# A change to a kernel

A Trainium2 kernel in raw Bass. Each change is traced through the code before it is run; then its result is given, and at the end why.

## The inputs

From the reference program:

~~~python
kernel_name = 'mk_vit_tower_d1_tok_img1024_r4_cdf952'
~~~

The reference program's inputs, by name, type and shape:

~~~text
x: float32 [16, 3, 256, 256]
L0_tok_scharr: float32 [2, 1, 3, 3]
L0_attn_W_dq: float32 [256, 64]
L0_attn_W_uq: float32 [64, 256]
L0_attn_W_dkv: float32 [256, 64]
L0_attn_W_uk: float32 [64, 256]
L0_attn_W_uv: float32 [64, 256]
L0_attn_W_o: float32 [256, 256]
L0_ffn_weight: float32 [256, 256]
~~~

## The kernel

This version passes the check below. Parts that the changes do not touch are left out, as marked.

~~~python
import concourse.bass as bass
from concourse import mybir
from contextlib import ExitStack
F32 = mybir.dt.float32
BF16 = mybir.dt.bfloat16
ALU = mybir.AluOpType
ACT = mybir.ActivationFunctionType
AX = mybir.AxisListType
P = 128
IMAGES = 16
CH = 3
S = 256
D = 256
T = S // P
DC = 64
H = 16
DK = D // H
GRAY = (0.2989, 0.587, 0.114)
EPS = 1e-5
TAPS = 3
FILTERS = 2
RB = 32
NB = S // RB
RI = RB + TAPS - 1
KC = TAPS * RI
FOOT = TAPS * RB
ROW_LOADS = TAPS + RI - RB
W2 = D + 2
PARTS = 3
SLOTS = 2 * PARTS
SLOTS_OF_PART = (slice(0, 5, 4), slice(1, 6, 4), slice(2, 4))
PRODUCTS = 6
FROM_Q = ((0, 0), (1, 0), (0, 2))
FROM_K = ((4, 1), (4, 1), (3, 1))
OPERAND_LOADS = len(FROM_Q) + len(FROM_K)
KQ = PRODUCTS * DK
KM = KQ + PARTS
G = 4
NG = H // G
HALF = H // T
VW = 32
NQ = S // VW
MASK = -3.0e38
SCALE = DK ** -0.5
FIRST = -4
LAST = IMAGES + 2
H_RING = 5
V_RING = 4
ST_RING = 3
ON_VECTOR = 2
BY_SCALAR = 5
def live(n):
    return 0 <= n < IMAGES
def upto(n):
    return min(max(n + 1, 0), IMAGES)
def head_of(g, i):
    return (g // 2) * HALF + g % 2 + 2 * i
def need(engine, semaphore, count):
    if count > 0:
        engine.wait_ge(semaphore, count)
def build(nc, x, scharr, w_dq, w_uq, w_dkv, w_uk, w_uv, w_o, w_ffn, out):
    gray_dram = nc.dram_tensor("gray_padded", [IMAGES, S + 2, W2], F32, kind="Internal").ap()
    parts_dram = nc.dram_tensor("qk_parts", [IMAGES, SLOTS, T, P, S], BF16, kind="Internal").ap()
    with ExitStack() as ctx:
        def sb(name, shape, dt=F32):
            return ctx.enter_context(nc.sbuf_tensor(name, shape, dt))
        def sem(name):
            return ctx.enter_context(nc.semaphore(name))
# ... lines 69 to 78 left out
        w_out = sb("w_out", [P, T, D])
        w_sign = sb("w_sign", [P, T, D])
# ... lines 81 to 94 left out
        h_ring = sb("h_ring", [P, H_RING, T, D])
# ... lines 96 to 117 left out
        a_t = sb("a_t", [P, 2, T, S])
        y = sb("y", [P, 2, T, D])
        stats2 = sb("stats2", [P, T, 6])
# ... lines 121 to 125 left out
        yn = sb("yn", [P, T, D])
        yn_t = sb("yn_t", [P, T, S])
        z = sb("z", [P, 2, T, D])
        bank = ctx.enter_context(nc.psum_tensor("bank", [P, 8, 512], F32))
        ps_hi = bank[:, 0:2, :].rearrange("p b (h s) -> p (b h) s", s=S)
        ps_edge = bank[:, 0:2, :].rearrange("p t (f w) -> p t f w", f=FILTERS)
        ps_edge2 = bank[:, 3:5, :].rearrange("p t (f w) -> p t f w", f=FILTERS)
        ps_lo = bank[:, 2, :].rearrange("p (h s) -> p h s", s=P)
        ps_k0 = bank[:, 3:5, :].rearrange("p b (h s) -> p (b h) s", s=S)
        ps_k1 = bank[:, 5, :].rearrange("p (h s) -> p h s", s=P)
        ps_mt = bank[:, 5, :].bitcast(BF16)
        ps_o = bank[:, 6, 0:S]
        ps_yt = bank[:, 6, :].rearrange("p (c s) -> p c s", c=T)
        ps_xt = bank[:, 6, :].rearrange("p (c s) -> p c s", c=T)
        ps_c = bank[:, 6, 0:S]
        ps_v = bank[:, 7, :].rearrange("p (t d) -> p t d", t=T)
        ps_z = bank[:, 7, :].rearrange("p (t d) -> p t d", t=T)
        ps_y = bank[:, 7, :].rearrange("p (t d) -> p t d", t=T)
        ps_qk = [bank[:, 7 - i, :].rearrange("p (t s) -> p t s", t=T) for i in range(2)]
        ps_w = bank[:, 7, :].rearrange("p (c o) -> p c o", c=T)
        taps_in = sem("taps_in")
        taps_ready = sem("taps_ready")
        ones_drawn = sem("ones_drawn")
        ones_in = sem("ones_in")
        ffn_in = sem("ffn_in")
        up_in = sem("up_in")
        weights_in = sem("weights_in")
        cleared = sem("cleared")
        out_in = sem("out_in")
        zeroed = sem("zeroed")
        edges_out = sem("edges_out")
        warmed = sem("warmed")
        drawn = sem("drawn")
        bordered = sem("bordered")
        band_step = sem("band_step")
# ... lines 161 to 174 left out
        z_out = [sem(f"z_out{s}") for s in range(2)]
# ... lines 176 to 205 left out
        max_hi_done = sem("max_hi_done")
        max_lo_done = sem("max_lo_done")
        cut = [sem(f"cut{i}") for i in range(4)]
        mt_done = sem("mt_done")
        mt_copied = sem("mt_copied")
        k0_done = sem("k0_done")
        k1_done = sem("k1_done")
        capped = sem("capped")
        exp0_done = sem("exp0_done")
        exp1_done = sem("exp1_done")
        o_done = sem("o_done")
        o_turned = sem("o_turned")
        recip_done = sem("recip_done")
        attn_done = sem("attn_done")
        at_done = sem("at_done")
        proj_done = sem("proj_done")
        y_done = sem("y_done")
        stats2_done = sem("stats2_done")
        mv2_done = sem("mv2_done")
        var2_done = sem("var2_done")
        less2_done = sem("less2_done")
        rstd2_done = sem("rstd2_done")
        shift2_done = sem("shift2_done")
        yn_done = sem("yn_done")
        yt_done = sem("yt_done")
        yt_copied = sem("yt_copied")
        ffn_done = sem("ffn_done")
        z_done = sem("z_done")
        block = ctx.enter_context(nc.Block())
        @block.sync
        def _(sp):
            def load_x(n):
                need(sp, gray_done, upto(n - 2))
                sp.dma_start(x_sb[:, n % 2, :, :, :],
                             x[n:n + 1].rearrange("a c (t p) w -> p (a c) t w", p=P)
                             ).then_inc(x_in[n % 2], 16)
            def store_gray(n):
                need(sp, gray_done, n + 1)
                if n < 2:
                    sp.wait_ge(bordered, 1)
                sp.dma_start(gray_dram[n:n + 1, 1:S + 1, :].rearrange("a (t p) w -> p (a t) w", p=P),
                             gray[:, n % 2, :, :]).then_inc(gray_out[n % 2], 16)
            def load_rows(n):
                image = n * ((S + 2) * W2)
                need(sp, filters_done, T * upto(n - 2))
                need(sp, gray_out[n % 2], 16 * (n // 2 + 1))
                if n < 2:
                    sp.wait_ge(edges_out, 32)
                for dx in range(TAPS):
                    sp.dma_start(rows[dx * RB:(dx + 1) * RB, n % 2, :, :],
                                 bass.AP(gray_dram.tensor, image + dx, [[W2, RB], [RB * W2, NB], [1, D]])
                                 ).then_inc(rows_in[n % 2], 16)
                for r in range(RI - RB):
                    sp.dma_start(rows[FOOT + r * TAPS:FOOT + (r + 1) * TAPS, n % 2, :, :],
                                 bass.AP(gray_dram.tensor, image + (RB + r) * W2,
                                         [[1, TAPS], [RB * W2, NB], [1, D]])
                                 ).then_inc(rows_in[n % 2], 16)
            def store_slots(n, slots, done):
                sp.dma_start(parts_dram[n:n + 1, slots].rearrange("a c t p s -> p (a c t) s"),
                             parts[:, n % 2, slots, :, :].rearrange("p c t s -> p (c t) s")).then_inc(done, 16)
            def store_parts(n):
                sp.wait_ge(part1_done, n + 1)
                for slots in (slice(0, 2), slice(4, 6)):
                    store_slots(n, slots, parts_out[n % 2])
            def store_third(n):
                sp.wait_ge(part2_done, n + 1)
                store_slots(n, SLOTS_OF_PART[2], third_out[n % 2])
            def load_operands(n, hf):
                slot = T * P * S
                sp.wait_ge(parts_out[n % 2], 2 * 16 * (n // 2 + 1))
                need(sp, k1_done, NG * (n - ST_RING + 1))
                for j in range(len(FROM_Q)):
                    if j == 2:
                        sp.wait_ge(third_out[n % 2], 16 * (n // 2 + 1))
                    for st, (first, stride) in ((q_st, FROM_Q[j]), (k_st, FROM_K[j])):
                        sp.dma_start(st[j * 2 * DK:(j + 1) * 2 * DK, n % ST_RING, hf, :, :],
                                     bass.AP(parts_dram.tensor, (n * SLOTS + first) * slot + hf * P * S,
                                             [[HALF * S, DK], [stride * slot, 2], [1, HALF * S]])
                                     ).then_inc(st_in[n % ST_RING][hf], 16)
            def store_z(n):
                need(sp, z_done, n + 1)
                sp.dma_start(out[n:n + 1].rearrange("a (t p) d -> p (a t) d", p=P),
                             z[:, n % 2, :, :]).then_inc(z_out[n % 2], 16)
            def load_taps():
                sp.dma_start(taps_row[:, :, :, :].rearrange("p f y x -> p (f y x)"),
                             bass.AP(scharr.tensor, scharr.offset, [[0, FOOT], [1, FILTERS * TAPS * TAPS]])
                             ).then_inc(taps_in, 16)
                for r in range(RI - RB):
                    sp.dma_start(taps[FOOT + r * TAPS:FOOT + (r + 1) * TAPS, :, :].unsqueeze(3),
                                 bass.AP(scharr.tensor, scharr.offset,
                                         [[1, TAPS], [TAPS * TAPS, FILTERS], [TAPS, TAPS], [1, 1]]),
                                 allow_slow_non_contiguous=True).then_inc(taps_in, 16)
            def load_outputs():
                sp.dma_start(raw_w[:, :, :], w_ffn.rearrange("(t p) i -> p t i", p=P)).then_inc(ffn_in, 16)
                sp.dma_start(w_out[:, :, :], w_o.rearrange("(t p) n -> p t n", p=P)).then_inc(out_in, 16)
            load_x(0)
            load_taps()
            sp.wait_ge(zeroed, 1)
            for row in (0, S + 1):
                sp.dma_start(gray_dram[:, row, :], zeros[:, :]).then_inc(edges_out, 16)
            load_x(1)
            store_gray(0)
# ... lines 308 to 332 left out
                if live(i + 1):
                    store_third(i + 1)
                if i == 1:
                    load_rows(4)
                if live(i + 1):
                    load_operands(i + 1, 0)
                    load_operands(i + 1, 1)
                if live(i + 5):
                    load_x(i + 5)
                if live(i + 4):
                    store_gray(i + 4)
                if live(i - 3):
                    store_z(i - 3)
                if live(i + 4):
                    load_rows(i + 4)
            for s in range(2):
                sp.wait_ge(z_out[s], 16 * IMAGES // 2)
        @block.gpsimd
        def _(pool):
            def draw_diagonals():
                for dx in range(TAPS):
                    if dx:
                        pool.wait_ge(drawn, dx)
                    part = diag[dx * RB:(dx + 1) * RB]
                    pool.affine_select(out=part, in_=part, compare_op=ALU.not_equal, fill=1.0,
                                       base=0, pattern=[[-1, TAPS], [-1, RB]],
                                       channel_multiplier=1).then_inc(drawn, 1)
                for dx in range(TAPS):
                    pool.wait_ge(drawn, TAPS + dx)
                    foot = diag[FOOT:P]
                    pool.affine_select(out=foot, in_=foot, compare_op=ALU.not_equal, fill=1.0,
                                       base=TAPS * RB - dx, pattern=[[-TAPS, TAPS], [-TAPS, RB]],
                                       channel_multiplier=1).then_inc(drawn, 1)
                pool.wait_ge(drawn, 2 * TAPS)
            def draw_masks():
                pool.wait_ge(cleared, 7)
                for m in (ident, ident_bf):
                    pool.affine_select(out=m[:, :], in_=m[:, :], compare_op=ALU.not_equal, fill=1.0, base=0,
                                       pattern=[[-1, P]], channel_multiplier=1).then_inc(drawn, 1)
                pool.affine_select(out=mask_qk[:, :, :], in_=mask_qk[:, :, :], compare_op=ALU.is_ge, fill=MASK,
                                   base=0, pattern=[[0, G], [-1, P]], channel_multiplier=1).then_inc(drawn, 1)
                pool.affine_select(out=mask_kq[:, :, :], in_=mask_kq[:, :, :], compare_op=ALU.is_ge, fill=MASK,
                                   base=0, pattern=[[0, 2], [1, P]], channel_multiplier=-1).then_inc(drawn, 1)
                pool.affine_select(out=cap_kq[:, :], in_=cap_kq[:, :], compare_op=ALU.is_ge, fill=MASK,
                                   base=0, pattern=[[1, P]], channel_multiplier=-1).then_inc(drawn, 1)
            def sum_edges(n):
                pool.wait_ge(abs_done, T * (n + 1))
                need(pool, y_done, upto(n - H_RING))
                need(pool, xn_done, T * upto(n - H_RING))
                pool.tensor_tensor(h_ring[:, n % H_RING, :, :], edge[:, :, 0, :], edge[:, :, 1, :],
                                   ALU.add).then_inc(h_done, 1)
            def root_x(n):
                pool.wait_ge(var_done, n + 1)
                pool.tensor_tensor(rstd[:, :], var[:, :], power[:, :], ALU.pow).then_inc(rstd_done, 1)
            def scale_x(n):
                pool.wait_ge(mv_done, T * (n + 1))
                need(pool, xn_done, T * n)
                pool.tensor_scalar(var[:, :], mv[:, :, 1], EPS, None, ALU.add).then_inc(var_done, 1)
                pool.tensor_scalar(less[:, :], mv[:, :, 0], -1.0, None, ALU.mult).then_inc(less_done, 1)
                pool.wait_ge(var_done, n + 1)
                pool.tensor_tensor(rstd[:, :], var[:, :], power[:, :], ALU.pow).then_inc(rstd_done, 1)
                pool.wait_ge(rstd_done, n + 1)
                pool.wait_ge(less_done, n + 1 - ON_VECTOR)
                pool.tensor_tensor(shift[:, :], less[:, :], rstd[:, :], ALU.mult).then_inc(shift_done, 1)
            def scale_y(n):
                pool.wait_ge(mv2_done, T * (n + 1))
                need(pool, yn_done, T * n)
                pool.tensor_scalar(var2[:, :], mv2[:, :, 1], EPS, None, ALU.add).then_inc(var2_done, 1)
                pool.tensor_scalar(less2[:, :], mv2[:, :, 0], -1.0, None, ALU.mult).then_inc(less2_done, 1)
                pool.wait_ge(var2_done, n + 1)
                pool.tensor_tensor(rstd2[:, :], var2[:, :], power[:, :], ALU.pow).then_inc(rstd2_done, 1)
                pool.wait_ge(rstd2_done, n + 1)
                pool.wait_ge(less2_done, n + 1)
                pool.tensor_tensor(shift2[:, :], less2[:, :], rstd2[:, :], ALU.mult).then_inc(shift2_done, 1)
            def third_part(n):
                pool.wait_ge(part1_done, n + 1)
                pool.tensor_tensor(parts[:, n % 2, SLOTS_OF_PART[2], :, :], rest[:, :, :, :],
                                   parts[:, n % 2, SLOTS_OF_PART[1], :, :],
                                   ALU.subtract).then_inc(part2_done, 1)
            def cut_max(n, hf):
                k = 2 * n + hf + 1
                half = top[:, :, hf, :, :].rearrange("p t i x -> p t (i x)")
                pool.wait_ge(max_hi_done, NG * n + 2 * hf + 2)
                pool.wait_ge(max_lo_done, NG * n + 2 * hf + 2)
                need(pool, mt_done, k - 1)
                pool.tensor_copy(top_parts[:, :, 0, :], half).then_inc(cut[0], 1)
# ... lines 419 to 426 left out
            def rest_of_gray(n):
                g = gray[:, n % 2, :, 1:D + 1]
                k = (CH - 1) * (n - BY_SCALAR)
                pool.wait_ge(red_done, n + 1)
                pool.wait_ge(scaled, k + 1)
                pool.tensor_tensor(g, x_sb[:, n % 2, 1, :, :], g, ALU.add).then_inc(green_done, 1)
                pool.wait_ge(scaled, k + 2)
                pool.wait_ge(green_done, n + 1)
                pool.tensor_tensor(g, x_sb[:, n % 2, 2, :, :], g, ALU.add).then_inc(gray_done, 1)
            def normalize(n, c):
                k = T * n + c + 1
                pool.wait_ge(recip_done, k)
                need(pool, at_done, k - T)
                pool.tensor_tensor(attn[:, c, :, :, :].rearrange("p q x d -> p x q d"), u[:, c, :, :, 0:DK],
                                   recip[:, c, :, :].unsqueeze(3).to_broadcast([P, 2, NQ, DK]),
                                   ALU.mult).then_inc(attn_done, 1)
# ... lines 443 to 484 left out
        def _(act):
            def load_projections():
                act.dma_start(w_c[:, :, 0:DC], w_dq.rearrange("(t p) c -> p t c", p=P)).then_inc(weights_in, 16)
                act.dma_start(w_c[:, :, DC:2 * DC], w_dkv.rearrange("(t p) c -> p t c", p=P)
                             ).then_inc(weights_in, 16)
                act.dma_start(raw_qk[0:DC, :], w_uq).then_inc(up_in, 16)
                act.dma_start(raw_qk[DC:2 * DC, :], w_uk).then_inc(up_in, 16)
                act.dma_start(w_v[DC:2 * DC, :], w_uv).then_inc(weights_in, 16)
            def set_ones():
                act.wait_ge(ones_drawn, 1)
                for s in range(ST_RING):
                    act.dma_start(k_st[KQ:KM, s, :, :, :].rearrange("p t h s -> p (t h s)"),
                                 ones[:, :]).then_inc(ones_in, 16)
            def first_gray(n):
                act.wait_ge(x_in[n % 2], 16 * (n // 2 + 1))
                need(act, gray_out[n % 2], 16 * (n // 2))
                nc.scalar.activation(gray[:, n % 2, :, 1:D + 1], x_sb[:, n % 2, 0, :, :],
                                     ACT.Copy, scale=GRAY[0]).then_inc(red_done, 1)
            def scale_colors(n):
                first_gray(n)
                for c in range(1, CH):
                    nc.scalar.activation(x_sb[:, n % 2, c, :, :], x_sb[:, n % 2, c, :, :],
                                         ACT.Copy, scale=GRAY[c]).then_inc(scaled, 1)
            def both_edges(n):
                need(act, h_done, n)
                for t in range(T):
                    act.wait_ge(filters_done, T * n + t + 1)
                    nc.scalar.activation(edge[:, t, :, :], (ps_edge2 if n == 2 else ps_edge)[:, t, :, :], ACT.Abs).then_inc(abs_done, 1)
            def normalize_x(n):
                act.wait_ge(shift_done, n + 1)
                need(act, xt_done, n)
                for t in range(T):
                    nc.scalar.activation(xn[:, t, :], h_ring[:, n % H_RING, t, :], ACT.Identity,
                                         bias=shift[:, t:t + 1], scale=rstd[:, t:t + 1]).then_inc(xn_done, 1)
            def copy_xt(n):
                act.wait_ge(xt_done, n + 1)
                need(act, c_done, n)
                nc.scalar.copy(xn_t[:, :, :], ps_xt).then_inc(xt_copied, 1)
            def copy_c(n):
                act.wait_ge(c_done, n + 1)
                need(act, v_done, n)
                nc.scalar.copy(c_t[:, :], ps_c).then_inc(c_copied, 1)
            def first_part(n):
                need(act, parts_out[n % 2], 2 * 16 * (n // 2))
                need(act, third_out[n % 2], 16 * (n // 2))
                act.wait_ge(qk_done, n + 1)
                for i in (1, 0):
                    nc.scalar.copy(parts[:, n % 2, 4 * i, :, :], ps_qk[i]).then_inc(part0_done, 1)
            def second_part_halves(n):
                for k, i in enumerate((1, 0)):
                    act.wait_ge(rest_done, 2 * n + k + 1)
                    nc.scalar.copy(parts[:, n % 2, 1 + 4 * i, :, :], rest[:, i, :, :]
                                   ).then_inc(part1_done if k else key_part1_done, 1)
            def second_part(n):
                act.wait_ge(rest_done, 2 * (n + 1))
                nc.scalar.copy(parts[:, n % 2, SLOTS_OF_PART[1], :, :], rest[:, :, :, :]).then_inc(part1_done, 1)
            def copy_v(n):
                act.wait_ge(v_done, n + 1)
                act.wait_ge(ones_set, 1)
                need(act, o_done, NG * upto(n - V_RING))
                nc.scalar.copy(v_ring[:, n % V_RING, :, :, 0:DK],
                               ps_v.rearrange("p t (h d) -> p t h d", d=DK)).then_inc(v_copied, 1)
            def copy_max_rows(n, hf):
                act.wait_ge(mt_done, 2 * n + hf + 1)
                need(act, row_in[0], 16 * (n + hf))
                need(act, row_in[1], 16 * n)
                nc.scalar.copy(top_rows[:, :], ps_mt[0:PARTS * HALF, 0:S]).then_inc(mt_copied, 1)
                act.wait_ge(mt_copied, 2 * n + hf + 1)
                act.dma_start(q_st[KQ:KM, n % ST_RING, hf, :, :], top_rows[:, :]).then_inc(row_in[hf], 16)
            def exp_first(n, g):
                at = NG * n + g
                act.wait_ge(k0_done, at + 1)
                need(act, o_done, at - NG + 1)
                nc.scalar.activation(probs[:, g, :, 0:S], ps_k0, ACT.Exp, scale=SCALE).then_inc(exp0_done, 1)
            def exp_second(n, g):
                at = NG * n + g
                act.wait_ge(capped, at + 1)
                nc.scalar.activation(probs[:, g, :, S:S + P], ps_k1, ACT.Exp, scale=SCALE).then_inc(exp1_done, 1)
            def normalize_y(n):
                act.wait_ge(shift2_done, n + 1)
                need(act, yt_done, n)
                for t in range(T):
                    nc.scalar.activation(yn[:, t, :], y[:, n % 2, t, :], ACT.Identity,
                                         bias=shift2[:, t:t + 1], scale=rstd2[:, t:t + 1]).then_inc(yn_done, 1)
            def copy_yt(n):
                act.wait_ge(yt_done, n + 1)
                need(act, ffn_done, n)
                nc.scalar.copy(yn_t[:, :, :], ps_yt).then_inc(yt_copied, 1)
            act.wait_ge(warmed, 1)
            nc.scalar.activation(first[:, :], first[:, :], ACT.Copy)
            act.wait_ge(bordered, 1)
            first_gray(0)
            first_gray(1)
            load_projections()
            set_ones()
            both_edges(0)
            normalize_x(0)
            first_gray(2)
            copy_xt(0)
            copy_c(0)
            first_gray(3)
            first_part(0)
            second_part_halves(0)
# ... lines 588 to 648 left out
        def _(dve):
            def make_band():
# ... lines 651 to 658 left out
                for f in range(FILTERS):
# ... lines 660 to 662 left out
                    for dy in range(1, TAPS):
                        dve.wait_ge(band_step, done)
                        nc.vector.scalar_tensor_tensor(band[0:KC, f, :], diag[0:KC, dy, :], taps[0:KC, f, dy:dy + 1],
                                                       band[0:KC, f, :], ALU.mult, ALU.add).then_inc(band_step, 1)
                        done += 1
                dve.wait_ge(band_step, done)
                nc.vector.tensor_scalar(band[0:KC, :, :], band[0:KC, :, :], 0.5, None,
                                        ALU.mult).then_inc(band_ready, 1)
            def make_up():
                dve.wait_ge(up_in, 2 * 16)
                nc.vector.tensor_copy(w_qk[:, :, :, :],
                                      raw_qk[:, :].rearrange("p (t h d) -> p t d h", t=T, d=DK)
                                      ).then_inc(up_ready, 1)
            def make_signs():
                dve.wait_ge(ffn_in, 16)
                nc.vector.tensor_scalar(above[:, :, :], raw_w[:, :, :], 0.0, None, ALU.is_gt).then_inc(compared, 1)
                dve.wait_ge(compared, 1)
                nc.vector.scalar_tensor_tensor(signs[:, :, :], raw_w[:, :, :], 0.0, above[:, :, :],
                                               ALU.is_lt, ALU.subtract).then_inc(signed, 1)
            def copy_signs():
                dve.wait_ge(turned, 1)
                nc.vector.tensor_scalar(w_sign[:, :, :], ps_w, -1.0, None, ALU.mult).then_inc(sign_ready, 1)
            def rest_of_gray(n):
                g = gray[:, n % 2, :, 1:D + 1]
                dve.wait_ge(red_done, n + 1)
                nc.vector.scalar_tensor_tensor(g, x_sb[:, n % 2, 1, :, :], GRAY[1], g,
                                               ALU.mult, ALU.add).then_inc(green_done, 1)
                dve.wait_ge(green_done, n + 1)
                nc.vector.scalar_tensor_tensor(g, x_sb[:, n % 2, 2, :, :], GRAY[2], g,
                                               ALU.mult, ALU.add).then_inc(gray_done, 1)
            def measure_h(n):
                dve.wait_ge(h_done, n + 1)
                for t in range(T):
                    nc.vector.bn_stats(stats[:, t, :], h_ring[:, n % H_RING, t, :]).then_inc(stats_done, 1)
                need(dve, shift_done, n)
                for t in range(T):
                    dve.wait_ge(stats_done, T * n + t + 1)
                    nc.vector.bn_aggr(mv[:, t, :], stats[:, t, :]).then_inc(mv_done, 1)
            def sum_and_scale(n):
                for t in range(T):
                    dve.wait_ge(abs_done, T * n + t + 1)
                    nc.vector.tensor_tensor(h_ring[:, n % H_RING, t, :], edge[:, t, 0, :], edge[:, t, 1, :],
                                            ALU.add).then_inc(h_done if t else top_h_done, 1)
                    dve.wait_ge(h_done if t else top_h_done, n + 1)
                    nc.vector.bn_stats(stats[:, t, :], h_ring[:, n % H_RING, t, :]).then_inc(stats_done, 1)
                need(dve, xn_done, T * n)
                for t in range(T):
                    dve.wait_ge(stats_done, T * n + t + 1)
                    nc.vector.bn_aggr(mv[:, t, :], stats[:, t, :]).then_inc(mv_done, 1)
                dve.wait_ge(mv_done, T * (n + 1))
                nc.vector.tensor_scalar(var[:, :], mv[:, :, 1], EPS, None, ALU.add).then_inc(var_done, 1)
                dve.wait_ge(rstd_done, n + 1)
                nc.vector.scalar_tensor_tensor(shift[:, :], mv[:, :, 0], -1.0, rstd[:, :],
                                               ALU.mult, ALU.mult).then_inc(shift_done, 1)
            def third_part_halves(n):
                for k, i in enumerate((1, 0)):
                    dve.wait_ge(part1_done if k else key_part1_done, n + 1)
                    nc.vector.tensor_tensor(parts[:, n % 2, 2 + i, :, :], rest[:, i, :, :],
                                            parts[:, n % 2, 1 + 4 * i, :, :], ALU.subtract
                                            ).then_inc(part2_done if k else key_part2_done, 1)
            def rest_of_parts(n):
                need(dve, part2_done, n)
                for k, i in enumerate((1, 0)):
                    dve.wait_ge(part0_done, 2 * n + k + 1)
                    nc.vector.tensor_tensor(rest[:, i, :, :], ps_qk[i], parts[:, n % 2, 4 * i, :, :],
                                            ALU.subtract).then_inc(rest_done, 1)
            def max_hi(n, g):
                if g % 2 == 0:
                    need(dve, cut[1], 2 * n - 1 + g // 2)
                dve.wait_ge(hi_done, NG * n + g + 1)
                nc.vector.tensor_reduce(top[:, 1, g // 2, :, g % 2], ps_hi, AX.X, ALU.max,
                                        negate=True).then_inc(max_hi_done, 1)
            def max_lo(n, g):
                dve.wait_ge(lo_done, NG * n + g + 1)
                nc.vector.tensor_reduce(top[:, 0, g // 2, :, g % 2], ps_lo, AX.X, ALU.max,
                                        negate=True).then_inc(max_lo_done, 1)
            def cap(n, g):
                dve.wait_ge(k1_done, NG * n + g + 1)
                nc.vector.tensor_tensor(ps_k1, ps_k1, cap_kq[:, :].unsqueeze(1).to_broadcast([P, G, P]),
                                        ALU.min).then_inc(capped, 1)
            def turn_values(n, g):
                c, x = g // 2, g % 2
                dve.wait_ge(o_done, NG * n + g + 1)
                need(dve, attn_done, T * (n - 1) + c + 1)
                nc.vector.transpose(u[:, c, x, :, :].rearrange("p q d -> p (q d)"), ps_o).then_inc(o_turned, 1)
            def invert(n, c):
                dve.wait_ge(o_turned, NG * n + 2 * c + 2)
                nc.vector.reciprocal(recip[:, c, :, :], u[:, c, :, :, DK]).then_inc(recip_done, 1)
            def turn_attn(n, c):
                dve.wait_ge(attn_done, T * n + c + 1)
                need(dve, proj_done, n - 1)
                nc.vector.transpose(a_t[:, n % 2, c, :],
                                    attn[:, c, :, :, :].rearrange("p q x d -> p (q x d)")).then_inc(at_done, 1)
            def add_y(n):
                dve.wait_ge(proj_done, n + 1)
                need(dve, yn_done, T * (n - 1))
                nc.vector.tensor_tensor(y[:, n % 2, :, :], ps_y, h_ring[:, n % H_RING, :, :],
                                        ALU.add).then_inc(y_done, 1)
            def measure_y(n):
                dve.wait_ge(y_done, n + 1)
                for t in range(T):
                    nc.vector.bn_stats(stats2[:, t, :], y[:, n % 2, t, :]).then_inc(stats2_done, 1)
                need(dve, shift2_done, n)
                for t in range(T):
                    dve.wait_ge(stats2_done, T * n + t + 1)
                    nc.vector.bn_aggr(mv2[:, t, :], stats2[:, t, :]).then_inc(mv2_done, 1)
            def add_z(n):
                dve.wait_ge(ffn_done, n + 1)
                need(dve, z_out[n % 2], 16 * (n // 2))
                nc.vector.tensor_tensor(z[:, n % 2, :, :], ps_z, y[:, n % 2, :, :], ALU.add).then_inc(z_done, 1)
            nc.vector.memset(first[:, :], 0.0).then_inc(warmed, 1)
            rest_of_gray(0)
            rest_of_gray(1)
            make_band()
            make_up()
            sum_and_scale(0)
            rest_of_gray(2)
            rest_of_gray(3)
            rest_of_parts(0)
            third_part_halves(0)
            sum_and_scale(1)
            rest_of_parts(1)
            third_part_halves(1)
            for i in range(LAST + 1):
# ... lines 787 to 802 left out
                if i == 1:
                    measure_h(3)
                    rest_of_parts(2)
                if live(i - 1) and i != 1:
                    turn_values(i - 1, 0)
                if live(i):
                    max_hi(i, 1)
                    max_lo(i, 1)
                if i == 1:
                    turn_values(0, 0)
                    rest_of_gray(4)
                if live(i - 2):
                    turn_attn(i - 2, 1)
                if i == 2:
                    make_signs()
                if live(i - 3):
                    add_z(i - 3)
                if live(i - 1):
                    cap(i - 1, 2)
                if live(i - 1):
                    turn_values(i - 1, 1)
                if live(i):
                    max_hi(i, 2)
                if i == 0:
                    measure_h(2)
                if i == 2:
                    copy_signs()
                if live(i - 1):
                    invert(i - 1, 0)
                if live(i):
                    max_lo(i, 2)
                if live(i - 2):
                    add_y(i - 2)
                if live(i - 1):
                    cap(i - 1, 3)
                if live(i - 1):
                    turn_values(i - 1, 2)
                if live(i):
                    max_hi(i, 3)
                if live(i - 2):
                    measure_y(i - 2)
                if live(i - 1):
                    turn_attn(i - 1, 0)
                if live(i):
                    max_lo(i, 3)
        @block.tensor
        def _(pe):
            two = G // 2
            def turn(dst, src, done):
                for c in range(T):
                    for t in range(T):
                        last = nc.tensor.transpose(dst[:, c, t * P:(t + 1) * P],
                                                   src[:, t, c * P:(c + 1) * P], ident[:, :])
                last.then_inc(done, 1)
            def product(dst, src_t, w, done):
                for t in range(T):
                    for c in range(T):
                        last = nc.tensor.matmul(dst[:, t, :], src_t[:, c, t * P:(t + 1) * P], w[:, c, :],
                                                start=(c == 0), stop=(c == T - 1))
                last.then_inc(done, 1)
            def filters(n):
                pe.wait_ge(rows_in[n % 2], ROW_LOADS * 16 * (n // 2 + 1))
                edges = ps_edge2 if n == 2 else ps_edge
                need(pe, max_hi_done, NG * upto(n - 3))
                need(pe, abs_done, T * n)
                for t in range(T):
                    for f in range(FILTERS):
                        for b in range(P // RB):
                            last = nc.tensor.matmul(edges[b * RB:(b + 1) * RB, t, f, :], band[0:KC, f, :],
                                                    rows[0:KC, n % 2, t * (P // RB) + b, :],
                                                    start=True, stop=True)
                    last.then_inc(filters_done, 1)
            def turn_x(n):
                pe.wait_ge(xn_done, T * (n + 1))
                need(pe, o_turned, NG * upto(n - 4) + (1 if live(n - 3) else 0) + (n == 3))
                need(pe, rest_done, 2 * n)
                need(pe, yt_copied, upto(n - 5))
                turn(ps_xt, xn, xt_done)
            def compress(n):
                pe.wait_ge(xt_copied, n + 1)
                need(pe, o_turned, NG * upto(n - 4) + (2 if live(n - 3) else 0))
                for c in range(T):
                    last = nc.tensor.matmul(ps_c, w_c[:, c, :], xn_t[:, c, :], start=(c == 0), stop=(c == T - 1))
                last.then_inc(c_done, 1)
            def expand_qk(n):
                pe.wait_ge(c_copied, n + 1)
                need(pe, o_turned, NG * upto(n - 4) + (3 if live(n - 3) else 0))
                need(pe, v_copied, upto(n - 1))
                need(pe, y_done, upto(n - 4))
                for t in range(T):
                    for i, low in ((0, 0), (1, DC)):
                        last = nc.tensor.matmul(ps_qk[i][:, t, :],
                                                w_qk[low:low + DC, t, :, :].rearrange("p d h -> p (d h)"),
                                                c_t[low:low + DC, :], start=True, stop=True)
                last.then_inc(qk_done, 1)
            def expand_v(n):
                pe.wait_ge(c_copied, n + 1)
                pe.wait_ge(rest_done, 2 * (n + 1))
                for t in range(T):
                    last = nc.tensor.matmul(ps_v[:, t, :], c_t[DC:2 * DC, t * P:(t + 1) * P], w_v[DC:2 * DC, :],
                                            start=True, stop=True)
                last.then_inc(v_done, 1)
            def hi_scores(n, g):
                q = q_st[0:KQ, n % ST_RING, g // 2, :, :]
# ... lines 907 to 912 left out
                for b in range(2):
# ... lines 914 to 917 left out
                    last = nc.tensor.matmul(ps_hi[:, b * two:(b + 1) * two, P:S], ident_bf[:, :],
                                            mask_qk[:, 0:two, :], start=False, stop=True,
                                            skip_group_check=True)
                last.then_inc(hi_done, 1)
            def lo_scores(n, g):
                q = q_st[0:KQ, n % ST_RING, g // 2, :, :]
                k = k_st[0:KQ, n % ST_RING, g // 2, :, :]
                need(pe, max_lo_done, NG * n + g)
                for i in range(G):
                    hh = g % 2 + 2 * i
                    nc.tensor.matmul(ps_lo[:, i, :], q[:, hh, 0:P], k[:, hh, 0:P],
                                     start=(i == 0), stop=False, skip_group_check=True)
                nc.tensor.matmul(ps_lo[:, :, :], ident_bf[:, :], mask_qk[:, :, :], start=False, stop=True,
                                 skip_group_check=True).then_inc(lo_done, 1)
            def key_scores_first(n, g):
                q = q_st[0:KM, n % ST_RING, g // 2, :, :]
                k = k_st[0:KM, n % ST_RING, g // 2, :, :]
                if g % 2 == 0:
                    pe.wait_ge(row_in[g // 2], 16 * (n + 1))
                if n == 0 and g == 0:
                    pe.wait_ge(abs_done, T * 3)
                need(pe, exp0_done, NG * n + g)
                for b in range(2):
                    for i in range(b * two, (b + 1) * two):
                        hh = g % 2 + 2 * i
                        nc.tensor.matmul(ps_k0[:, i, :], k[:, hh, 0:P], q[:, hh, :],
                                         start=(i == b * two), stop=False, skip_group_check=True)
                    last = nc.tensor.matmul(ps_k0[:, b * two:(b + 1) * two, 0:P], ident_bf[:, :],
                                            mask_kq[:, 0:two, :], start=False, stop=True,
                                            skip_group_check=True)
                last.then_inc(k0_done, 1)
            def key_scores_second(n, g):
                q = q_st[0:KM, n % ST_RING, g // 2, :, :]
                k = k_st[0:KM, n % ST_RING, g // 2, :, :]
                need(pe, exp1_done, NG * n + g)
                if g == 1:
                    need(pe, mt_copied, 2 * (n + 1))
                if g == 3:
                    need(pe, mt_copied, 2 * (n + 1) + (1 if live(n + 1) else 0))
                for i in range(G):
                    hh = g % 2 + 2 * i
                    last = nc.tensor.matmul(ps_k1[:, i, :], k[:, hh, P:S], q[:, hh, P:S],
                                            start=True, stop=True)
                last.then_inc(k1_done, 1)
            def values(n, g):
                at = NG * n + g
# ... lines 964 to 980 left out
                for i in range(G):
                    last = nc.tensor.matmul(ps_o[i * VW:(i + 1) * VW, P:S],
                                            v_ring[:, n % V_RING, 1, head_of(g, i), :],
                                            probs[:, g, i, S:S + P], start=False, stop=True,
                                            skip_group_check=True)
                last.then_inc(o_done, 1)
            def turn_max(n, hf):
                pe.wait_ge(cut[3], 2 * n + hf + 1)
                if hf:
                    need(pe, exp1_done, NG * n + 1)
                else:
                    need(pe, exp1_done, NG * upto(n - 2) + (3 if live(n - 1) else 0))
                need(pe, mt_copied, 2 * n + hf)
                for t in range(T):
                    last = nc.tensor.transpose(ps_mt[0:PARTS * HALF, t * P:(t + 1) * P],
                                               top_parts[:, t, :, :].rearrange("p c h -> p (c h)"),
                                               ident_bf[:, :])
                last.then_inc(mt_done, 1)
            def project(n):
                pe.wait_ge(at_done, T * (n + 1))
                need(pe, z_done, upto(n - 1))
                need(pe, v_copied, upto(n + 3))
                product(ps_y, a_t[:, n % 2, :, :], w_out, proj_done)
            def turn_y(n):
                pe.wait_ge(yn_done, T * (n + 1))
                need(pe, o_turned, NG * upto(n + 1))
                need(pe, rest_done, 2 * upto(n + 4))
                turn(ps_yt, yn, yt_done)
            def feed_forward(n):
                pe.wait_ge(yt_copied, n + 1)
                need(pe, v_copied, upto(n + 4))
                product(ps_z, yn_t, w_sign, ffn_done)
            def keep_warm(count):
                for _ in range(count):
                    nc.tensor.matmul(bank[:, 5, :], ident_bf[:, :], mask_qk[:, :, :], start=True, stop=True)
            pe.wait_ge(drawn, 2 * TAPS + 5)
            keep_warm(36)
            pe.wait_ge(band_ready, 1)
            for i in range(FIRST, LAST + 1):
                if i == 1:
                    pe.wait_ge(ones_in, ST_RING * 16)
                if live(i - 1):
                    key_scores_first(i - 1, 0)
                    key_scores_second(i - 1, 0)
                if i == 1:
                    turn_x(2)
                if live(i - 2):
# ... lines 1028 to 1045 left out
                    expand_qk(2)
                elif live(i - 1):
                    values(i - 1, 0)
                if live(i):
                    hi_scores(i, 1)
                    lo_scores(i, 1)
                if i == 1:
                    values(0, 0)
                    expand_v(2)
                if i == 0:
                    expand_v(1)
                    filters(2)
                    turn_max(0, 0)
                if live(i + 2) and i not in (0, 1):
                    turn_x(i + 2)
                if live(i - 3):
                    feed_forward(i - 3)
                if live(i - 1):
                    key_scores_first(i - 1, 2)
                    key_scores_second(i - 1, 2)
                    values(i - 1, 1)
                if live(i):
                    hi_scores(i, 2)
                    lo_scores(i, 2)
                if i == 1:
                    turn_x(3)
                if i == -2:
                    pe.wait_ge(weights_in, 3 * 16)
                if i == 2:
                    pe.wait_ge(signed, 1)
                    pe.wait_ge(v_copied, 4)
                    turn(ps_w, signs, turned)
                if live(i + 2) and i:
                    compress(i + 2)
                if i == -2:
                    pe.wait_ge(up_ready, 1)
                if live(i) and i:
                    turn_max(i, 0)
                if i == 2:
                    pe.wait_ge(out_in, 16)
                    pe.wait_ge(sign_ready, 1)
                if live(i - 2):
                    project(i - 2)
                if live(i - 1):
                    key_scores_first(i - 1, 3)
                    key_scores_second(i - 1, 3)
                    values(i - 1, 2)
                if live(i):
                    hi_scores(i, 3)
                    lo_scores(i, 3)
                if live(i + 2) and i:
                    expand_qk(i + 2)
                if live(i + 3) and i != -1:
                    filters(i + 3)
                if i == -3:
                    keep_warm(10)
_INS = ['x', 'L0_tok_scharr', 'L0_attn_W_dq', 'L0_attn_W_uq', 'L0_attn_W_dkv', 'L0_attn_W_uk',
        'L0_attn_W_uv', 'L0_attn_W_o', 'L0_ffn_weight']
def kernel(**inputs):
# ... lines 1105 to 1110 left out
    for name in _INS:
        a = _np.ascontiguousarray(inputs[name])
        arrays[f"in_{name}"] = a
        args.append(nc.dram_tensor(f"in_{name}", a.shape, _mybir.dt.from_np(a.dtype), kind="ExternalInput").ap())
    out = nc.dram_tensor("out_dram", (IMAGES, S, D), F32, kind="ExternalOutput").ap()
# ... lines 1116 to 1119 left out
~~~

## The check

Each version is built for the chip and then run in the instruction-level simulator with its race detector on. The run must end, and the outputs must be finite and agree with the reference within bounds. A version can fail by a data race, a semaphore race, a deadlock, NaN or inf, wrong values, a read of memory that it has not written, or a refusal by the build. The simulator fills memory that was never written with NaN and refuses most reads of bytes that still belong to an earlier tile.

## Change 1, to the kernel above

~~~diff
--- before.py
+++ after.py
@@ -142,6 +142,7 @@
         ps_z = bank[:, 7, :].rearrange("p (t d) -> p t d", t=T)
         ps_y = bank[:, 7, :].rearrange("p (t d) -> p t d", t=T)
         ps_qk = [bank[:, 7 - i, :].rearrange("p (t s) -> p t s", t=T) for i in range(2)]
+        ps_last = bank[:, 2, :].rearrange("p (t d) -> p t d", t=T)
         ps_w = bank[:, 7, :].rearrange("p (c o) -> p c o", c=T)
         taps_in = sem("taps_in")
         taps_ready = sem("taps_ready")
@@ -219,6 +220,10 @@
         attn_done = sem("attn_done")
         at_done = sem("at_done")
         proj_done = sem("proj_done")
+        top_proj_done = sem("top_proj_done")
+        top_ffn_done = sem("top_ffn_done")
+        top_z_done = sem("top_z_done")
+        top_y_done = sem("top_y_done")
         y_done = sem("y_done")
         stats2_done = sem("stats2_done")
         mv2_done = sem("mv2_done")
@@ -283,6 +288,11 @@
                                              [[HALF * S, DK], [stride * slot, 2], [1, HALF * S]])
                                      ).then_inc(st_in[n % ST_RING][hf], 16)
             def store_z(n):
+                if n == IMAGES - 1:
+                    for t in range(T):
+                        sp.wait_ge(z_done if t else top_z_done, n + 1 if t else 1)
+                        sp.dma_start(out[n, t * P:(t + 1) * P, :], z[:, n % 2, t, :]).then_inc(z_out[n % 2], 16)
+                    return
                 need(sp, z_done, n + 1)
                 sp.dma_start(out[n:n + 1].rearrange("a (t p) d -> p (a t) d", p=P),
                              z[:, n % 2, :, :]).then_inc(z_out[n % 2], 16)
@@ -345,8 +355,8 @@
                     store_z(i - 3)
                 if live(i + 4):
                     load_rows(i + 4)
-            for s in range(2):
-                sp.wait_ge(z_out[s], 16 * IMAGES // 2)
+            sp.wait_ge(z_out[0], 16 * IMAGES // 2)
+            sp.wait_ge(z_out[1], 16 * (IMAGES // 2 + 1))
         @block.gpsimd
         def _(pool):
             def draw_diagonals():
@@ -754,21 +764,36 @@
                 nc.vector.transpose(a_t[:, n % 2, c, :],
                                     attn[:, c, :, :, :].rearrange("p q x d -> p (q x d)")).then_inc(at_done, 1)
             def add_y(n):
+                if n == IMAGES - 1:
+                    dve.wait_ge(yn_done, T * (n - 1))
+                    for t in range(T):
+                        dve.wait_ge(proj_done if t else top_proj_done, n + 1 if t else 1)
+                        nc.vector.tensor_tensor(y[:, n % 2, t, :], ps_last[:, t, :], h_ring[:, n % H_RING, t, :],
+                                                ALU.add).then_inc(y_done if t else top_y_done, 1)
+                        dve.wait_ge(y_done if t else top_y_done, n + 1 if t else 1)
+                        nc.vector.bn_stats(stats2[:, t, :], y[:, n % 2, t, :]).then_inc(stats2_done, 1)
+                    return
                 dve.wait_ge(proj_done, n + 1)
                 need(dve, yn_done, T * (n - 1))
                 nc.vector.tensor_tensor(y[:, n % 2, :, :], ps_y, h_ring[:, n % H_RING, :, :],
                                         ALU.add).then_inc(y_done, 1)
             def measure_y(n):
                 dve.wait_ge(y_done, n + 1)
-                for t in range(T):
+                for t in range(T if n < IMAGES - 1 else 0):
                     nc.vector.bn_stats(stats2[:, t, :], y[:, n % 2, t, :]).then_inc(stats2_done, 1)
                 need(dve, shift2_done, n)
                 for t in range(T):
                     dve.wait_ge(stats2_done, T * n + t + 1)
                     nc.vector.bn_aggr(mv2[:, t, :], stats2[:, t, :]).then_inc(mv2_done, 1)
             def add_z(n):
+                need(dve, z_out[n % 2], 16 * (n // 2))
+                if n == IMAGES - 1:
+                    for t in range(T):
+                        dve.wait_ge(ffn_done if t else top_ffn_done, n + 1 if t else 1)
+                        nc.vector.tensor_tensor(z[:, n % 2, t, :], ps_z[:, t, :], y[:, n % 2, t, :],
+                                                ALU.add).then_inc(z_done if t else top_z_done, 1)
+                    return
                 dve.wait_ge(ffn_done, n + 1)
-                need(dve, z_out[n % 2], 16 * (n // 2))
                 nc.vector.tensor_tensor(z[:, n % 2, :, :], ps_z, y[:, n % 2, :, :], ALU.add).then_inc(z_done, 1)
             nc.vector.memset(first[:, :], 0.0).then_inc(warmed, 1)
             rest_of_gray(0)
@@ -815,6 +840,9 @@
                     turn_attn(i - 2, 1)
                 if i == 2:
                     make_signs()
+                if i == LAST - 1:
+                    add_y(i - 2)
+                    measure_y(i - 2)
                 if live(i - 3):
                     add_z(i - 3)
                 if live(i - 1):
@@ -831,15 +859,17 @@
                     invert(i - 1, 0)
                 if live(i):
                     max_lo(i, 2)
-                if live(i - 2):
+                if live(i - 2) and i < LAST - 1:
                     add_y(i - 2)
+                    if i >= LAST - 3:
+                        measure_y(i - 2)
                 if live(i - 1):
                     cap(i - 1, 3)
                 if live(i - 1):
                     turn_values(i - 1, 2)
                 if live(i):
                     max_hi(i, 3)
-                if live(i - 2):
+                if live(i - 2) and i < LAST - 3:
                     measure_y(i - 2)
                 if live(i - 1):
                     turn_attn(i - 1, 0)
@@ -854,11 +884,13 @@
                         last = nc.tensor.transpose(dst[:, c, t * P:(t + 1) * P],
                                                    src[:, t, c * P:(c + 1) * P], ident[:, :])
                 last.then_inc(done, 1)
-            def product(dst, src_t, w, done):
+            def product(dst, src_t, w, done, top_done=None):
                 for t in range(T):
                     for c in range(T):
                         last = nc.tensor.matmul(dst[:, t, :], src_t[:, c, t * P:(t + 1) * P], w[:, c, :],
                                                 start=(c == 0), stop=(c == T - 1))
+                    if t == 0 and top_done:
+                        last.then_inc(top_done, 1)
                 last.then_inc(done, 1)
             def filters(n):
                 pe.wait_ge(rows_in[n % 2], ROW_LOADS * 16 * (n // 2 + 1))
@@ -998,6 +1030,10 @@
                 last.then_inc(mt_done, 1)
             def project(n):
                 pe.wait_ge(at_done, T * (n + 1))
+                if n == IMAGES - 1:
+                    pe.wait_ge(max_lo_done, NG * IMAGES)
+                    product(ps_last, a_t[:, n % 2, :, :], w_out, proj_done, top_proj_done)
+                    return
                 need(pe, z_done, upto(n - 1))
                 need(pe, v_copied, upto(n + 3))
                 product(ps_y, a_t[:, n % 2, :, :], w_out, proj_done)
@@ -1009,6 +1045,10 @@
             def feed_forward(n):
                 pe.wait_ge(yt_copied, n + 1)
                 need(pe, v_copied, upto(n + 4))
+                if n >= IMAGES - 2:
+                    pe.wait_ge(z_done, n)
+                    product(ps_z, yn_t, w_sign, ffn_done, top_ffn_done if n == IMAGES - 1 else None)
+                    return
                 product(ps_z, yn_t, w_sign, ffn_done)
             def keep_warm(count):
                 for _ in range(count):
@@ -1058,8 +1098,13 @@
                     turn_max(0, 0)
                 if live(i + 2) and i not in (0, 1):
                     turn_x(i + 2)
+                if i == LAST - 1:
+                    keep_warm(6)
+                    project(i - 2)
                 if live(i - 3):
                     feed_forward(i - 3)
+                if i == LAST - 1:
+                    keep_warm(14)
                 if live(i - 1):
                     key_scores_first(i - 1, 2)
                     key_scores_second(i - 1, 2)
@@ -1084,7 +1129,7 @@
                 if i == 2:
                     pe.wait_ge(out_in, 16)
                     pe.wait_ge(sign_ready, 1)
-                if live(i - 2):
+                if live(i - 2) and i < LAST - 1:
                     project(i - 2)
                 if live(i - 1):
                     key_scores_first(i - 1, 3)
~~~

### Trace

1. The diff, in order.
 - `ps_last`: a new view of PSUM bank 2 as [128, 2, 256] fp32, the bank of `ps_lo`.
 - Four new semaphores: `top_proj_done`, `top_ffn_done`, `top_z_done`, `top_y_done`.
 - `store_z(15)`: two DMAs, both incrementing `z_out[1]`. The final waits become 128 for `z_out[0]` and 144 for `z_out[1]`.
 - `add_y(15)`: split by t. It reads `ps_last`, writes `y[:, 1]` and runs `bn_stats` inline; `measure_y(15)` drops its own `bn_stats`.
 - `add_z`: the `z_out` wait moves first; n = 15 is split by t on bank 7.
 - DVE loop: `add_y(15)`/`measure_y(15)` run before `add_z(14)` at i = 17; `measure_y` moves earlier for i = 15 and 16.
 - `product`: an optional increment after t = 0.
 - `project(15)` targets bank 2 and waits on `max_lo_done`. `feed_forward` for n ≥ 14 waits for `z_done`.
 - PE loop: `keep_warm(6)`, `project(15)`, `feed_forward(14)`, `keep_warm(14)` at i = 17.

2. Loop ends. `LAST` is 18. `i - 2` is 15 at i = 17 and `i - 3` is 15 at i = 18. The late call `if live(i - 2) and i < LAST - 1: project(i - 2)` covers n = 0..14, and the new block covers 15. On DVE `add_y` has the same split. `measure_y` runs late for n = 0..12 (i < 15), directly after `add_y` for 13 and 14, and in the new block for 15. Each image is handled once.

3. Output counts. Odd images 1..13 give seven increments of 16 on `z_out[1]`, and image 15 gives two: 9 × 16 = 144 = `16 * (IMAGES // 2 + 1)`. `add_z(15)` waits for 112, the seven earlier stores, before either new store can start. The Trainium skill's DMA page warns that partial completions of two DMAs can mix on one semaphore. The only wait covering both asks for their full sum, so no partial value is used. Each DMA is [128, 256] on both sides.

4. Does `project(15)` overwrite live scores in bank 2? `pe.wait_ge(max_lo_done, NG * IMAGES)` asks for 64, which `max_lo(15, 3)` supplies at DVE i = 15. It is the last reader of `ps_lo`, and no later `lo_scores` is live. The old bank 2 use is closed.

5. Is bank 7 still ordered without the old `z_done` wait in `project(15)`? `feed_forward(14)` waits for `yt_copied` 15, which follows `add_y(14)` through normalization. It also waits for `z_done` 14, so `add_z(13)` has read. `feed_forward(15)` waits for `z_done` 15, so `add_z(14)` has finished. Closed against earlier tenants.

6. Deadlock at i = 17? PE `project(15)` needs `at_done` 32, and DVE's `turn_attn(15, 1)` precedes `add_y(15)`. DVE then needs `proj_done` 16 from that project and `shift2_done` 15. The latter depends on `measure_y(14)`, already issued at DVE i = 16. `add_z(14)` then needs `feed_forward(14)`, which follows the project on PE. No cycle appears in the printed lines; the pool schedule is left out.

7. Statistics. `add_y(15)` waits for each half's completion before `bn_stats` reads it: `top_y_done` 1, then `y_done` 16. `stats2_done` reaches 31 and 32, as `measure_y` asks. Could `bn_stats(15)` overwrite `stats2` while `bn_aggr(14)` reads it? `feed_forward(14)` consumes `turn_y(14)`, which must stand earlier on PE, in the lines left out before the new project. Its printed body waits for `yn_done` 30, which follows image 14's aggregation. `y[:, 1]` was last read for image 13: normalization is covered by `yn_done` 28, and `add_z(13)` by the `z_done` 14 in `project(14)`. Closed.

8. `keep_warm(6)` writes bank 5, shared with `ps_k1`. Its last user is `exp_second(15, 3)`. `values(15, 3)`, which consumes that result, is not printed at its call, and the top of `values` is left out; that ordering cannot be read off. It is not used for the verdict.

9. Now the split in `product(ps_last, ..., proj_done, top_proj_done)`. For t = 0, two matmuls write columns 0..255 of bank 2, and the second increments `top_proj_done`. PE proceeds immediately to t = 1: two matmuls into columns 256..511. There is no wait between them.
 DVE meanwhile passes `dve.wait_ge(proj_done if t else top_proj_done, n + 1 if t else 1)` at t = 0 and reads `ps_last[:, 0, :]`. Are the halves in different banks? `bank` is [P, 8, 512] fp32, and `bank[:, 2, :]` is 512 × 4 = 2048 bytes, exactly one bank. Both halves sit in it, on all 128 partitions and hence all four quadrants.
 The bytes are disjoint, but the Trainium skill's PSUM page says a TensorE write and a VectorE access to one bank and quadrant collide even at disjoint columns. The hardware does not arbitrate, and colliding reads can return wrong data. Guarding must be by bank and quadrant, not by address.

10. Does another line hold DVE back until t = 1 is done? The earlier wait is `yn_done` 28, and only the t = 1 pass waits for `proj_done` 16. Does PE wait for `top_y_done`? It does not; only DVE waits on that name. So the t = 0 read and the t = 1 writes are unordered and start from the same event. By contrast, `both_edges` in the passing code reads per t, but `ps_edge` places t on separate banks, so its early start does not share a bank.

11. The same happens at i = 18. `feed_forward(15)` increments `top_ffn_done` after columns 0..255 of bank 7 and goes on to columns 256..511. `add_z(15)` reads `ps_z[:, 0, :]` once `top_ffn_done` is 1. No wait separates that read from the t = 1 matmuls. This is a second instance.

12. Weighing. Counts, old tenants and the visible wait graph hold. Two reads share a PSUM bank with matmuls nothing orders against them, and `add_y(15)` on bank 2 is met first. The overlap is missing an ordering on every schedule. A detector that compares only byte ranges would let the disjoint halves through, which is the main path to a pass. The forecast is a PSUM bank conflict, reported as a data race.

Verdict before the run: it fails with a data race (chance of passing: 36 in 100).

### Result

The version failed with a data race.

~~~text
PsumBankConflict: PSUM bank conflict (core 0): DVE READ(bank) and the earlier PE WRITE(bank) both use PSUM bank 2, partitions 0-31, and nothing orders them: the earlier instruction is PE instruction #2614 and engine DVE is only synchronized with PE instructions through #2612.
Prior Instruction I-7516 :  PE Matmult out=[dt.float32@bank_set+1280:[[4096, 128], [1, 256]]] in=[dt.float32@w_out_set+256:[[512, 128], [1, 256]], dt.float32@a_t_set+896:[[1024, 128], [1, 128]]] start_tensor_calc=False stop_tensor_calc=True tile_size=(128, 128) tile_position=(0, 0)  update:S[proj_done]++1
Current Instruction I-3871 : DVE TensorTensor wait:S[top_proj_done]>=1 out=[dt.float32@y_set+512:[[1024, 128], [1, 256]]] in=[dt.float32@bank_set+1024:[[4096, 128], [1, 256]], dt.float32@h_ring_set:[[2560, 128], [1, 256]]] op=AluOpType.add  update:S[top_y_done]++1
~~~

## Trying a fix

Steps 9 to 11 found it: PE #2614, I-7516, writes `bank` +1280 while DVE I-3871 reads +1024 after `top_proj_done` alone. Repair: put the halves in banks 1 and 2, for `project(15)` and the twin `feed_forward(15)`, preserving the early starts.

~~~diff
--- before.py
+++ after.py
@@ -143,5 +143,5 @@
         ps_y = bank[:, 7, :].rearrange("p (t d) -> p t d", t=T)
         ps_qk = [bank[:, 7 - i, :].rearrange("p (t s) -> p t s", t=T) for i in range(2)]
-        ps_last = bank[:, 2, :].rearrange("p (t d) -> p t d", t=T)
+        ps_last = bank[:, 1:3, 0:D]
         ps_w = bank[:, 7, :].rearrange("p (c o) -> p c o", c=T)
         taps_in = sem("taps_in")
@@ -791,5 +791,5 @@
                     for t in range(T):
                         dve.wait_ge(ffn_done if t else top_ffn_done, n + 1 if t else 1)
-                        nc.vector.tensor_tensor(z[:, n % 2, t, :], ps_z[:, t, :], y[:, n % 2, t, :],
+                        nc.vector.tensor_tensor(z[:, n % 2, t, :], ps_last[:, t, :], y[:, n % 2, t, :],
                                                 ALU.add).then_inc(z_done if t else top_z_done, 1)
                     return
@@ -1032,4 +1032,5 @@
                 pe.wait_ge(at_done, T * (n + 1))
                 if n == IMAGES - 1:
+                    pe.wait_ge(max_hi_done, NG * IMAGES)
                     pe.wait_ge(max_lo_done, NG * IMAGES)
                     product(ps_last, a_t[:, n % 2, :, :], w_out, proj_done, top_proj_done)
@@ -1048,5 +1049,6 @@
                 if n >= IMAGES - 2:
                     pe.wait_ge(z_done, n)
-                    product(ps_z, yn_t, w_sign, ffn_done, top_ffn_done if n == IMAGES - 1 else None)
+                    product(ps_last if n == IMAGES - 1 else ps_z, yn_t, w_sign, ffn_done,
+                            top_ffn_done if n == IMAGES - 1 else None)
                     return
                 product(ps_z, yn_t, w_sign, ffn_done)
~~~

Each early DVE read now has a bank that PE has finished. Waits for 64 of `max_hi_done` and `max_lo_done` release banks 1 and 2 from the scores. `feed_forward(15)` reuses them after `z_done` 15, which DVE issues after both `add_y(15)` reads. No count changes. The remaining risk is bank 5 under `keep_warm`, whose ordering likely rests on left-out `values` lines, or another hidden fault; a pass is expected. Chance of passing: 88 in 100.

The patched version passed the check.

The run confirms the patched version under the check; it was not run on a chip. The patch cures the fault: each half has its own bank and both early starts stay, so no overlap is given up. The `feed_forward(15)` hunk was not tested alone, and neither was the `max_hi_done` wait; the failing run stopped at bank 2. The bank 5 remark in the forecast is a guess at left-out `values` lines, marked as likely.

## Why change 1 failed

The deciding rule is the Trainium skill's PSUM page: guard by bank × quadrant, not by address. Before the change, the increment came after all four matmuls, and `add_y` waited for `proj_done`.

A chip may be harmed too: the page measured `PSUM_COLLISION` and wrong reads at disjoint columns when the accesses overlap. This kernel on a chip: not run.

The trace in hindsight. The forecast was right. Steps 9 and 10 decided it, and both hold. The result settles step 12's doubt: the detector does not compare byte ranges alone; it reported this pair by bank and partitions, although the bytes are disjoint.

Step 11's second instance, `add_z(15)` on bank 7, was not reached by the failing run. The patched version does not have it: `feed_forward(15)` now writes its halves to banks 1 and 2, and its wait for `z_done` 15 comes after both `add_y(15)` reads, since DVE issues `add_z(14)` later.

Step 8 rested on the left-out top of `values` and an unprinted call; step 6 noted the unprinted pool schedule. The passing run reported no fault at either.

To carry over. When one completion semaphore is split so that a reader starts after half of a matmul product, check that the half still being written lies in another PSUM bank or quadrant, or that some other wait orders its matmuls and the read; disjoint columns are not enough.
